# A change to a kernel

A Trainium2 kernel in raw Bass. Each change is traced through the code before it is run; then its result is given, and at the end why.

## The inputs

The reference program's inputs, by name, type and shape:

~~~text
x: float32 [4, 512, 256]
fside_16xSxS_0: float32 [16, 512, 512]
cond_64: float32 [4, 64]
mask_BxS_bk0: bool [4, 512]
mask_BxS_bf1: bool [4, 512]
L0_cond_g_in: float32 [256]
L0_cond_null_attn_bias: float32 [16]
L0_cond_Wq: float32 [256, 1024]
L0_cond_Wkv: float32 [256, 128]
L0_cond_Wo: float32 [1024, 256]
L0_cond_g_out: float32 [256]
L0_ffn_weight: float32 [256, 256]
L1_cond_g_norm: float32 [256]
L1_cond_Wq: float32 [256, 1024]
L1_cond_Wkv: float32 [256, 128]
L1_cond_q_scale: float32 [64]
L1_cond_k_scale: float32 [64]
L1_cond_null_attn_bias: float32 [16]
L1_cond_w0: float32 [1, 256]
L1_cond_b0: float32 [256]
L1_cond_g0: float32 [256]
L1_cond_w1: float32 [256, 256]
L1_cond_b1: float32 [256]
L1_cond_g1: float32 [256]
L1_cond_w2: float32 [256, 16]
L1_cond_b2: float32 [16]
L1_cond_Wout: float32 [1024, 256]
L1_cond_g_out: float32 [256]
L1_ffn_w_router: float32 [256, 8]
L1_ffn_w1: float32 [8, 256, 1024]
L1_ffn_w2: float32 [8, 1024, 256]
L1_ffn_bias: float32 [1, 1, 256]
L2_cond_wt: float32 [8, 256]
L2_cond_wg: float32 [8, 64]
L2_cond_w_gate: float32 [8, 256, 128]
L2_cond_w_up: float32 [8, 256, 128]
L2_cond_w_down: float32 [8, 128, 256]
L2_cond_sw_gate: float32 [256, 256]
L2_cond_sw_up: float32 [256, 256]
L2_cond_sw_down: float32 [256, 256]
L2_ffn_Wr: float32 [256, 8]
L2_ffn_W1: float32 [8, 256, 1024]
L2_ffn_W2: float32 [8, 1024, 256]
L3_cond_g_norm: float32 [256]
L3_cond_Wq: float32 [256, 1024]
L3_cond_Wkv: float32 [256, 128]
L3_cond_q_scale: float32 [64]
L3_cond_k_scale: float32 [64]
L3_cond_null_attn_bias: float32 [16]
L3_cond_w0: float32 [1, 256]
L3_cond_b0: float32 [256]
L3_cond_g0: float32 [256]
L3_cond_w1: float32 [256, 256]
L3_cond_b1: float32 [256]
L3_cond_g1: float32 [256]
L3_cond_w2: float32 [256, 16]
L3_cond_b2: float32 [16]
L3_cond_Wout: float32 [1024, 256]
L3_cond_g_out: float32 [256]
L3_ffn_gate_w: float32 [8, 256]
L3_ffn_w1: float32 [8, 256, 512]
L3_ffn_w2: float32 [8, 512, 256]
L3_ffn_w3: float32 [8, 256, 512]
~~~

## The kernel

This version passes the check below. Parts that the changes do not touch are left out, as marked.

~~~python
from contextlib import ExitStack, contextmanager
import concourse.bass as bass
from concourse import mybir
F32 = mybir.dt.float32
BF16 = mybir.dt.bfloat16
I32 = mybir.dt.int32
U8 = mybir.dt.uint8
ALU = mybir.AluOpType
ACT = mybir.ActivationFunctionType
AX = mybir.AxisListType
ds = bass.ds
P = 128
B, S, D = 4, 512, 256
# ... lines 14 to 17 left out
H, DH = 16, 64
# ... lines 19 to 23 left out
class Memory:
# ... lines 25 to 40 left out
    def sem(self, name):
        self.semaphores.append(self.nc.alloc_semaphore(name=f"{self.prefix}_{name}"))
        return self.semaphores[-1]
# ... lines 44 to 69 left out
def make_constants(nc, c, x):
    with ExitStack() as stack:
        m = Memory(nc, stack, "const")
        filled = m.sem("filled")
        done = m.sem("done")
# ... lines 75 to 91 left out
def relative_bias(nc, c, layers):
    with ExitStack() as stack:
# ... lines 94 to 106 left out
        loaded = [m.sem(f"loaded{j}") for j in J]
        rev_stored = [m.sem(f"rev_stored{j}") for j in J]
        names = "dist_made link mv_ready rooting rstd_ready pre_ready act_ready t_ready t_copied h_ready o_ready row_ready".split()
        (dist_made, link_s, mv_ready, rooting, rstd_ready, pre_ready, act_ready, t_ready, t_copied, h_ready, o_ready, row_ready) = (m.sem(x) for x in names)
# ... lines 111 to 218 left out
NULLS = 2 * DH + H
def attention_inputs(nc, c, l, w, cond, mask, stack, block):
# ... lines 221 to 224 left out
    wq = m.sb("wq", [P, KD, H * DH])
# ... lines 226 to 228 left out
    null_k, nsq, nn = m.sb("null_k", [P, DH]), m.sb("nsq", [P, DH]), m.sb("nn", [P, 1])
    qs, ks = m.sb("qs", [P, DH]), m.sb("ks", [P, DH])
    stats, mv = m.sb("stats", [P, B, QT, 6]), m.sb("mv", [P, B, QT, 2])
    xn = c.h
    kf, ksq, kn = m.sb("kf", [P, B, QT, DH]), m.sb("ksq", [P, QT, DH]), m.sb("kn", [P, B, QT])
    kdup = [m.sb(f"kdup{n}", [P, QT, 2, DH]) for n in range(2)]
    sq = [m.sb(f"sq{n}", [P, H, DH]) for n in range(2)]
    q_sb = [m.sb(f"q_sb{n}", [P, H, DH]) for n in range(4)] if cosine else None
# ... lines 237 to 241 left out
    (loaded, cleared, link_s, xn_ready, xt_ready, xt_copied, kv_ready, kv_read, kdup_ready, kt_ready, kt_copied, wn_ready) = (m.sem(s) for s in names)
    names = "mv_ready rooting rstd_ready null_summed null_floored null_root k_summed k_floored k_root q_summed q_floored q_root".split()
    (mv_ready, rooting, rstd_ready, null_summed, null_floored, null_root, k_summed, k_floored, k_root, q_summed, q_floored, q_root) = (m.sem(s) for s in names)
    names = "q_ready q_copied q_squared q_kept qt_ready qt_copied_a qt_copied_v nsn_scaled nsn_ready".split()
    (q_ready, q_copied, q_squared, q_kept, qt_ready, qt_copied_a, qt_copied_v, nsn_scaled, nsn_ready) = (m.sem(s) for s in names)
# ... lines 247 to 249 left out
    def _(sp):
# ... lines 251 to 255 left out
        sp.dma_start(wkv[:, :, 0:2 * DH], w["Wkv"].rearrange("(k p) n -> p k n", p=P)).then_inc(loaded, 16)
        sp.dma_start(wq[:], w["Wq"].rearrange("(k p) n -> p k n", p=P)).then_inc(loaded, 16)
        for n in range(2):
            sp.dma_start(mask_w[DH * n:DH * n + 1, :], mask.rearrange("b s -> (b s)").rearrange("(a n) -> a n", a=1)).then_inc(loaded, 16)
# ... lines 260 to 292 left out
    def _(dve):
# ... lines 294 to 298 left out
        def null_and_mask():
# ... lines 300 to 307 left out
            for n in range(2):
                at = slice(DH * n, DH * n + 1)
# ... lines 310 to 314 left out
            flat = wq[:].rearrange("p k (h d) -> p (k h) d", d=DH)
            pair = null_k[:].unsqueeze(1).to_broadcast([P, H, DH])
            for k in range(KD):
                link(nc.vector.scalar_tensor_tensor(out=sq[k][:], in0=flat[:, H * k:H * (k + 1), :], scalar=-1.0 if cosine else -DH ** -0.5, in1=pair,
                                                    op0=ALU.mult, op1=ALU.mult))
                nc.vector.tensor_reduce(wkv[:, k, 2 * DH:], sq[k][:], AX.X, ALU.add).then_inc(wn_ready, 1)
# ... lines 321 to 339 left out
        def keys(b):
            dve.wait_ge(kv_read, 3 * (b + 1))
            if cosine:
                dve.wait_ge(k_root, b + 1)
                link(nc.vector.tensor_tensor(kf[:, b, :, :], kf[:, b, :, :], kn[:, b, :].unsqueeze(2).to_broadcast([P, QT, DH]), ALU.mult))
            if b >= 2:
                dve.wait_ge(kt_ready, b - 1)
            for n in range(2):
                if cosine:
                    nc.vector.tensor_tensor(kdup[b % 2][:, :, n, :], kf[:, b, :, :], ks[:].unsqueeze(1).to_broadcast([P, QT, DH]), ALU.mult).then_inc(kdup_ready, 1)
                else:
                    nc.vector.tensor_scalar(kdup[b % 2][:, :, n, :], kf[:, b, :, :], DH ** -0.5, None, ALU.mult).then_inc(kdup_ready, 1)
# ... lines 352 to 354 left out
        def keep_q(t):
            dve.wait_ge(q_copied, t + 1)
            dve.wait_ge(q_root, t + 1)
            nc.vector.tensor_tensor(q_sb[t % 4][:], q_sb[t % 4][:], qn[:, t, :].unsqueeze(2).to_broadcast([P, H, DH]), ALU.mult).then_inc(q_kept, 1)
# ... lines 359 to 395 left out
    def _(a):
        def take_xt(b):
            a.wait_ge(xt_ready, b + 1)
            for k in range(KD):
                nc.scalar.activation(c.xt[:, k, S * b:S * (b + 1)], x_ps[:, k, :], ACT.Copy, scale=g[:, k:k + 1]).then_inc(xt_copied, 1)
        def take_kv(b):
            a.wait_ge(kv_ready, b + 1)
            kv = x_ps[:].rearrange("p k s -> p (k s)").rearrange("p (k s) -> p k s", k=KD)[:, :, 0:2 * NULLS].rearrange("p k (t n) -> p k t n", n=NULLS)
            nc.scalar.activation(kf[:, b, :, :].rearrange("p (k t) d -> p k t d", k=KD), kv[:, :, :, 0:DH], ACT.Copy).then_inc(kv_read, 1)
            nc.scalar.activation(c.v[:, QT * b:QT * (b + 1), :].rearrange("p (k t) d -> p k t d", k=KD), kv[:, :, :, DH:2 * DH], ACT.Copy).then_inc(kv_read, 1)
            nc.scalar.activation(c.nsn[:, b, :, :].rearrange("p (k t) d -> p k t d", k=KD), kv[:, :, :, 2 * DH:], ACT.Copy).then_inc(kv_read, 1)
        def take_kt(b):
            a.wait_ge(kt_ready, b + 1)
            nc.scalar.activation(c.kt[:, b, :], x_ps[:, 0, :], ACT.Copy).then_inc(kt_copied, 1)
        def take_q(t):
# ... lines 411 to 414 left out
            nc.scalar.activation(q_sb[t % 4][:].rearrange("p h d -> p (h d)"), flat, ACT.Copy).then_inc(q_copied, 1)
# ... lines 416 to 420 left out
        def turned_q(t):
            a.wait_ge(qt_ready, t + 1)
            nc.scalar.activation(c.qt[:, :, P * t:P * (t + 1)], qt_ps[:], ACT.Copy).then_inc(qt_copied_a, 1)
        def take_qt(n):
            b, i = wide_q[n]
            a.wait_ge(q_ready, n + 1)
            nc.scalar.activation(c.qt[:, i, S * b:S * (b + 1)], q_ps[n // 2 % 2][:, n % 2, :], ACT.Copy).then_inc(qt_copied_a, 1)
# ... lines 428 to 482 left out
                last = nc.tensor.transpose(x_ps[:, 0, t * P:(t + 1) * P], kdup[b % 2][:, t, :, :].rearrange("p n d -> p (n d)"), c.ident[:])
            last.then_inc(kt_ready, 1)
        def project_q(t):
            if t >= 2:
                pe.wait_ge(q_copied, t - 1)
                pe.wait_ge(q_squared, t - 1)
            for n in range(2):
                for k in range(KD):
                    last = nc.tensor.matmul(q_ps[t % 2][:, n, :], c.xt[:, k, P * t:P * (t + 1)], wq[:, k, S * n:S * (n + 1)], start=(k == 0), stop=(k == KD - 1))
            last.then_inc(q_ready, 1)
        def turn_q(t):
            pe.wait_ge(q_kept, t + 1)
            if t:
                pe.wait_ge(qt_copied_a, t)
            for i in range(HP):
                last = nc.tensor.transpose(qt_ps[:, i, :], q_sb[t % 4][:, 2 * i:2 * i + 2, :].rearrange("p h d -> p (h d)"), c.ident[:])
            last.then_inc(qt_ready, 1)
        def project_qt(n):
            b, i = wide_q[n]
            if n >= 4:
                pe.wait_ge(qt_copied_v if n % 2 else qt_copied_a, n // 2 - 1)
            for k in range(KD):
                last = nc.tensor.matmul(q_ps[n // 2 % 2][:, n % 2, :], wq[:, k, P * i:P * (i + 1)], c.xt[:, k, S * b:S * (b + 1)], start=(k == 0), stop=(k == KD - 1))
            last.then_inc(q_ready, 1)
        pe.wait_ge(loaded, 16 * n_loads)
        turn_x(0)
        for b in range(B):
            pe.wait_ge(xt_copied, KD * (b + 1))
            if cosine:
                for j in range(QT):
                    t = QT * b + j
                    project_q(t)
                    if j == 0:
                        project_kv(b)
                    if j == 2 and b + 1 < B:
                        turn_x(b + 1)
                    if j == 3:
                        turn_k(b)
                    if t >= 2:
                        turn_q(t - 2)
            else:
                for i in range(HP):
                    project_qt(HP * b + i)
                    if i == 1:
                        project_kv(b)
                    if i == 4 and b + 1 < B:
                        turn_x(b + 1)
                    if i == 7:
                        turn_k(b)
        if cosine:
            for t in (NT - 2, NT - 1):
                turn_q(t)
def rounds(engine, n, one):
    one(0, True, False)
    with engine.Fori(1, n - 1) as i:
        one(i, False, False)
    one(n - 1, False, True)
def counted(engine, value):
    return value if isinstance(value, int) else engine.to_reg(value)
def attention(nc, c, l, bias_of, causal_select):
    cosine = l != 0
    ORDER = (0, 3, 1, 2)
    NG = HP * QT
    NP = NG * B
    ROUND = QT * B
    LAG = 3
    with ExitStack() as stack:
        m = Memory(nc, stack, f"att{l}")
        if cosine:
            bias = [[m.sb(f"bias{n}{hh}", [P, S]) for hh in range(2)] for n in range(2)]
        else:
            bias = [[[m.sb(f"bias{n}{hh}{q}", [P, P * (q + 1)]) for q in range(QT)] for hh in range(2)] for n in range(2)]
        sc = [c.h[:, QT * n:QT * (n + 1), :].rearrange("p t d -> p (t d)").rearrange("p (h s) -> p h s", h=2) for n in range(4)]
        pr = [m.sb(f"pr{n}", [P, 2, S]) for n in range(3)]
        pt = [m.sb(f"pt{n}", [P, 2 * S]) for n in range(4)]
        nmax, rsum, rinv = (m.sb(x, [P, B, QT, H]) for x in ("nmax", "rsum", "rinv"))
        rexp = m.sb("rexp", [P, B, 2, DH])
        rb_sb = m.sb("rb_sb", [P, B, P])
        s_ps = [[m.ps(f"s_ps{n}{hh}", [P, S]) for hh in range(2)] for n in range(2)]
        pt_ps = m.ps("pt_ps", [P, 2, 2 * QT, DH])
# ... lines 563 to 585 stand in the diff
                sp.wait_ge(c.bands_stored, 32)
            for i in range(HP):
                if i >= 2:
                    sp.wait_ge(s_read, 2 * ROUND * (i - 1))
                if cosine:
                    for hh in range(2):
                        sp.dma_start(bias[i % 2][hh][:], bias_of(i, hh)).then_inc(bias_loaded[i % 2][0], 16)
                else:
                    for q in ORDER:
                        for hh in range(2):
                            sp.dma_start(bias[i % 2][hh][q][:], bias_of(i, hh, q)).then_inc(bias_loaded[i % 2][q], 16)
        @block.gpsimd
        def _(pool):
            def select(i, q):
                if causal_select:
                    pool.wait_ge(bias_loaded[i % 2][q], 32 * (i // 2 + 1))
                    for hh in range(2):
                        diag = bias[i % 2][hh][q][:, P * q:P * (q + 1)]
                        pool.affine_select(out=diag, in_=diag, compare_op=ALU.is_ge, fill=NEG, base=0,
                                           pattern=[[-1, P]], channel_multiplier=1).then_inc(bias_ready, 1)
            for q in ORDER[0:2]:
                select(0, q)
            for G in range(NG):
                if G + 2 < NG:
                    i, q, _ = steps[B * (G + 2)]
                    select(i, q)
                pool.wait_ge(s_read, 2 * B * (G + 1))
                pool.tensor_tensor(group_ap(c.p_null, G), group_ap(nmax, G), group_ap(c.nsn, G), ALU.subtract).then_inc(null_less, 1)
                pool.wait_ge(null_ready, G + 1)
                pool.wait_ge(p_ready, 2 * B * (G + 1))
                pool.tensor_tensor(group_ap(rsum, G), group_ap(rsum, G), group_ap(c.p_null, G), ALU.add).then_inc(sum_ready, 1)
                pool.wait_ge(rinv_ready, G + 1)
                if G:
                    pool.wait_ge(rb_ready, G)
                pool.tensor_copy(rexp[:], group_ap(rinv, G).unsqueeze(3).to_broadcast([P, B, 2, DH])).then_inc(rexp_ready, 1)
                pool.tensor_tensor(group_ap(c.p_null, G), group_ap(c.p_null, G), group_ap(rinv, G), ALU.mult).then_inc(null_out, 1)
            pool.wait_ge(null_out, NG)
        @block.vector
        def _(dve):
            def largest(p):
                i, q, b = steps[p]
                n = P * (q + 1)
                if p % B == 0:
                    if causal_select:
                        dve.wait_ge(bias_ready, 2 * (p // B + 1))
                    elif p % ROUND == 0:
                        dve.wait_ge(bias_loaded[i % 2][0], 32 * (i // 2 + 1))
                for hh in range(2):
                    h = 2 * i + hh
                    dve.wait_ge(s_ready, 2 * p + hh + 1)
                    if p >= 4:
                        dve.wait_ge(p_ready, 2 * (p - 4) + hh + 1)
# ... lines 638 to 647 stand in the diff
            def put_out(G):
                i, q, _ = steps[B * G]
                dve.wait_ge(rb_copied, G + 1)
                dve.wait_ge(pv_done, B * (G + 1))
                nc.vector.tensor_tensor(c.out_t[:, i, :].rearrange("p (b q s) -> p b q s", b=B, q=QT)[:, :, q, :],
                                        o_ps[:], rb_sb[:], ALU.mult).then_inc(out_ready, 1)
            largest(0)
# ... lines 655 to 661 stand in the diff
                if p % B == 2 and p > B:
                    put_out(p // B - 1)
            dve.wait_ge(out_ready, NG)
        @block.scalar
        def _(a):
            def exponentials(p):
                i, q, b = steps[p]
                n = P * (q + 1)
                for hh in range(2):
# ... lines 671 to 687 stand in the diff
                    a.wait_ge(out_ready, G)
                nc.scalar.activation(rb_sb[:], rb_ps[:], ACT.Copy).then_inc(rb_copied, 1)
            for p in range(NP + 4):
                if p < NP:
# ... lines 692 to 698 stand in the diff
        @block.tensor
        def _(pe):
            def scores(p):
                i, q, b = steps[p]
                n = P * (q + 1)
                tok = slice(S * b + P * q, S * b + P * (q + 1))
                for hh in range(2):
                    d = slice(DH * hh, DH * (hh + 1))
                    if p >= 2:
                        pe.wait_ge(s_read, 2 * (p - 2) + hh + 1)
                    nc.tensor.matmul(s_ps[p % 2][hh][:, 0:n], c.ones_b[d, :], c.kmask[d, b, 0:n], start=True, stop=False)
                for hh in range(2):
                    d = slice(DH * hh, DH * (hh + 1))
                    nc.tensor.matmul(s_ps[p % 2][hh][:, 0:n], c.qt[d, i, tok], c.kt[d, b, 0:n], start=False, stop=True).then_inc(s_ready, 1)
# ... lines 713 to 719 stand in the diff
                        for n in range(2):
# ... lines 721 to 727 stand in the diff
                    pe.wait_ge(rb_copied, G)
                for b in range(B):
                    last = nc.tensor.transpose(rb_ps[:, b, :], rexp[:, b, :, :].rearrange("p n d -> p (n d)"), c.ident[:])
# ... lines 731 to 737 stand in the diff
                    for hh in range(2):
                        last = nc.tensor.matmul(o_ps[DH * hh:DH * (hh + 1), b, :], c.v[:, QT * b + kb, :],
                                                pt[p % 4][:, P * ((q + 1) * hh + kb):P * ((q + 1) * hh + kb + 1)], start=(kb == 0), stop=(kb == q))
                last.then_inc(pv_done, 1)
            scores(0)
            scores(1)
            for p in range(NP + 4):
                if p + 2 < NP:
                    scores(p + 2)
                if p < NP:
                    turn(p)
                if p % B == 1 and p > B:
                    turn_sums(p // B - 1)
                if LAG <= p < NP + LAG:
                    values(p - LAG)
def attention_output(nc, c, l, w_out, g_out, cond, later, stack, block):
    m = Memory(nc, stack, f"out{l}")
    wo = m.sb("wo", [P, HP, D])
    g = m.sb("g", [P, D])
    null_v = m.sb("null_v", [P, 1])
    null_cols = m.sb("null_cols", [P, HP, H])
    null_w = m.sb("null_w", [H, D])
    pn_t = m.sb("pn_t", [H, 2, S])
    yn = m.sb("yn", [P, 2, QT, D])
    stats, mv = m.sb("stats", [P, QT, 6]), m.sb("mv", [P, QT, 2])
    y_ps = [m.ps(f"y_ps{n}", [P, QT, D]) for n in range(2)]
    two_banks = m.ps("two_banks", [P, KD, S])
    pn_ps, nw_ps = two_banks[:, 0, :], two_banks[:, 1, 0:D]
    loaded, cleared, cols_ready, nw_ready, nw_copied = (m.sem(x) for x in ("loaded", "cleared", "cols_ready", "nw_ready", "nw_copied"))
    pn_ready, pn_copied, y_ready, yn_ready, h_ready, link_s = (m.sem(x) for x in ("pn_ready", "pn_copied", "y_ready", "yn_ready", "h_ready", "link"))
    mv_ready, rooting, rstd_ready = m.sem("mv_ready"), m.sem("rooting"), m.sem("rstd_ready")
    @block.sync
    def _(sp):
        sp.dma_start(wo[:], w_out.rearrange("(c p) n -> p c n", p=P)).then_inc(loaded, 16)
        sp.dma_start(g[:], row(g_out)).then_inc(loaded, 16)
        for n in range(2):
            sp.dma_start(null_v[DH * n:DH * (n + 1), :], cond[1:2, :].rearrange("a d -> d a")).then_inc(loaded, 16)
        for dst, src, semaphore in later:
            sp.dma_start(dst, src).then_inc(semaphore, 16)
    @block.gpsimd
    def _(pool):
        pool.memset(null_cols[:], 0.0).then_inc(cleared, 1)
        pool.wait_ge(loaded, 64)
        for b in range(B):
            pool.wait_ge(mv_ready, QT * (b + 1))
            inverse_root(pool, c, mv[:, :, 1], ALU.add, EPS, rooting, b + 1, rstd_ready)
            pool.wait_ge(yn_ready, QT * (b + 1))
            pool.tensor_tensor(c.h[:, QT * b:QT * (b + 1), :], yn[:, b % 2, :, :], g[:].unsqueeze(1).to_broadcast([P, QT, D]),
                               ALU.mult).then_inc(h_ready, 1)
        pool.wait_ge(h_ready, B)
    @block.scalar
    def _(a):
        a.wait_ge(nw_ready, 1)
        nc.scalar.activation(null_w[:], nw_ps[0:H, :], ACT.Copy).then_inc(nw_copied, 1)
        for b in range(B):
            a.wait_ge(pn_ready, b + 1)
            if b >= 2:
                a.wait_ge(y_ready, b - 1)
            nc.scalar.activation(pn_t[:, b % 2, :], pn_ps[0:H, :], ACT.Copy).then_inc(pn_copied, 1)
    @block.vector
    def _(dve):
        linked = [0]
        def link(ins):
            linked[0] += 1
            ins.then_inc(link_s, 1)
            dve.wait_ge(link_s, linked[0])
        dve.wait_ge(loaded, 64)
        dve.wait_ge(cleared, 1)
        flat = null_cols[:].rearrange("p c h -> p (c h)")
        for n in range(2):
            rows = slice(DH * n, DH * (n + 1))
            nc.vector.tensor_copy(flat[rows, n:n + (H + 2) * (HP - 1) + 1:H + 2], null_v[rows, :].to_broadcast([DH, HP])).then_inc(cols_ready, 1)
        for b in range(B):
            dve.wait_ge(y_ready, b + 1)
            for t in range(QT):
                nc.vector.bn_stats(stats[:, t, :], y_ps[b % 2][:, t, :]).then_inc(link_s, 1)
            linked[0] += QT
            dve.wait_ge(link_s, linked[0])
            for t in range(QT):
                nc.vector.bn_aggr(mv[:, t, :], stats[:, t, :]).then_inc(mv_ready, 1)
# ... lines 818 to 848 left out
class TernaryLinear:
    def __init__(self, nc, c, weight, stack):
# ... lines 851 to 856 left out
        names = "loaded part_ready sum_ready w_ready wt_ready wt_copied ht_ready ht_copied y_ready x_ready link".split()
        (self.loaded, self.part_ready, self.sum_ready, self.w_ready, self.wt_ready, self.wt_copied, self.ht_ready, self.ht_copied,
         self.y_ready, self.x_ready, self.link_s) = (m.sem(x) for x in names)
    def prepare(self, block):
# ... lines 861 to 866 left out
        def _(dve):
# ... lines 868 to 874 left out
            dve.wait_ge(self.sum_ready, 1)
# ... lines 876 to 881 left out
        def _(pe):
            pe.wait_ge(self.part_ready, 1)
            nc.tensor.matmul(self.s_ps[:], c.ones_f[:], part[:], start=True, stop=True).then_inc(self.sum_ready, 1)
    def apply(self, block, h_ready, h_ps, y_ps, y_read):
# ... lines 886 to 894 left out
        def _(a):
            a.wait_ge(self.wt_ready, 1)
            for k in range(KD):
                nc.scalar.activation(w_t[:, k, :], h_ps[:, k, 0:D], ACT.Copy).then_inc(self.wt_copied, 1)
            for b in range(B):
# ... lines 900 to 902 left out
                for k in range(KD):
                    nc.scalar.activation(h_t[:, b % 2, k, :], h_ps[:, k, :], ACT.Copy).then_inc(self.ht_copied, 1)
# ... lines 905 to 932 left out
def shared(nc, stack):
# ... lines 934 to 936 left out
    c.before, c.ones_b = m.sb("before", [P, P], BF16), m.sb("ones_b", [P, P], BF16)
# ... lines 938 to 940 left out
    c.x_loaded, c.bands_stored, c.rows_cleared = m.sem("x_loaded"), m.sem("bands_stored"), m.sem("rows_cleared")
    return c
def attention_memory(nc, stack, c, l):
    m = Memory(nc, stack, f"mem{l}")
    c.kt = m.sb("kt", [P, B, S])
    c.v = m.sb("v", [P, NT, DH])
# ... lines 947 to 960 left out
def route(nc, c, mx, src, w_router, sorted_rows, r, ahead, stack, block, after=None, beside=None, cond=None, w_cond=None):
# ... lines 962 to 964 left out
    g_t, wg_t = m.sb("g_t", [DH, B]), m.sb("wg_t", [DH, E])
# ... lines 966 to 983 left out
    (loaded, iota_ready, iota_f, wt_ready, wr_ready, xt_ready, xt_copied, logits_ready, lg_ready, exp_ready, sel_ready, rank_ready,
     pos_ready, link_s) = (m.sem(x) for x in names)
# ... lines 986 to 1016 left out
    def _(a):
        if mx.by_rows:
            a.wait_ge(wt_ready, 1)
            nc.scalar.activation(wr[:], w_ps, ACT.Copy).then_inc(wr_ready, 1)
        for b in range(B):
            for k in range(KD):
                a.wait_ge(xt_ready, KD * b + k + 1)
                nc.scalar.activation(c.xt[:, k, S * b:S * (b + 1)], x_ps[k][:], ACT.Copy).then_inc(xt_copied, 1)
# ... lines 1025 to 1029 left out
    def _(pe):
# ... lines 1031 to 1035 left out
        for b in range(B + 1):
# ... lines 1037 to 1045 left out
            if b >= 1:
# ... lines 1047 to 1051 left out
                for t in range(QT * (b - 1), QT * b):
# ... lines 1053 to 1055 left out
                    if cond is not None:
                        last = nc.tensor.matmul(l_ps[:, t, :], g_t[:, b - 1:b].to_broadcast([DH, P]), wg_t[:], start=False, stop=True)
# ... lines 1058 to 1140 left out
class CapacityWeights:
    def __init__(self, nc, stack, mx, w1, w2):
# ... lines 1143 to 1145 left out
        self.w1_loaded, self.w2_loaded = ([m.sem(f"{x}_loaded{n}") for n in range(2)] for x in ("w1", "w2"))
# ... lines 1147 to 1150 left out
def experts_by_capacity(nc, c, mx, cw, sorted_rows, expert_rows, r, func, bias=None):
# ... lines 1152 to 1154 left out
    with ExitStack() as stack:
# ... lines 1156 to 1163 left out
        xs_loaded = [m.sem(f"xs_loaded{n}") for n in range(2)]
        bias_sb = m.sb("bias", [P, D]) if bias is not None else None
        names = "xt_ready xt_copied h_ready hid_ready y_ready y_copied bias_loaded prepared".split()
        (xt_ready, xt_copied, h_ready, hid_ready, y_ready, y_copied, bias_loaded, prepared) = (m.sem(x) for x in names)
# ... lines 1168 to 1280 left out
class TileWeights:
    def __init__(self, nc, stack, mx, weights):
# ... lines 1283 to 1287 left out
        self.loaded = m.sem("loaded")
        self.loads = [(t[:], w.rearrange("e (k p) f -> p (e k) f", p=P), self.loaded)
                      for t, w in zip((self.wa, self.wb, self.wd), weights)]
def experts_by_tile(nc, c, mx, tw, sorted_rows, expert_rows, r):
# ... lines 1292 to 1295 left out
    with ExitStack() as stack:
# ... lines 1297 to 1309 left out
        xs_loaded = [m.sem(f"xs_loaded{n}") for n in range(G)]
# ... lines 1311 to 1313 left out
        (xt_ready, xt_copied, ab_ready, act_ready, lin_ready, hid_ready, ht_ready, ht_copied, y_ready, y_copied) = (m.sem(x) for x in names)
# ... lines 1315 to 1318 left out
        def _(sp):
# ... lines 1320 to 1323 left out
            with sp.Fori(0, R - 1) as i:
                for n in range(G):
                    turned = sp.to_reg(i * G + n + 1)
                    sp.wait_ge(xt_ready, 1)
                    sp.wait_ge(xt_ready, turned)
# ... lines 1329 to 1382 left out
        def _(a):
            def one(i, first, last):
                for n in range(G + (2 if last else 0)):
                    if n < G:
# ... lines 1387 to 1391 left out
                        nc.scalar.activation(act[n % 2][:], a_ps[n % 2][:, 0:F], ACT.Copy if mx.gate else ACT.Silu).then_inc(act_ready, 1)
                    if n < G + 1 and not (first and n < 1):
# ... lines 1394 to 1397 left out
                        nc.scalar.activation(hid_t[v % 2][:], t_ps[:], ACT.Copy).then_inc(ht_copied, 1)
                    if not (first and n < 2):
# ... lines 1400 to 1403 left out
                        nc.scalar.activation(ys[v % G][:], y_ps[v % 2][:], ACT.Copy).then_inc(y_copied, 1)
# ... lines 1405 to 1429 left out
def combine(nc, c, mx, expert_rows, r, start, dst, stack, block, rows=None):
# ... lines 1431 to 1433 left out
    cleared, added = m.sem("cleared"), m.sem("added")
# ... lines 1435 to 1458 left out
class SharedExpert:
    def __init__(self, nc, c, w_gate, w_up, w_down, stack):
# ... lines 1461 to 1469 left out
        (self.loaded, self.gu_ready, self.act_ready, self.lin_ready, self.hid_ready, self.ht_ready, self.ht_copied, self.y_ready,
         self.h_ready) = (m.sem(x) for x in names)
# ... lines 1472 to 1501 left out
    def scalar(self, a):
        nc = self.nc
        for t in range(NT + 2):
            if t < NT:
# ... lines 1506 to 1508 left out
                nc.scalar.activation(self.act[t % 2][:], self.gu_ps[t % 2][:, 0, :], ACT.Copy).then_inc(self.act_ready, 1)
            if 1 <= t <= NT:
# ... lines 1511 to 1513 left out
                nc.scalar.activation(self.hid_t[(t - 1) % 2][:], self.t_ps[:], ACT.Copy).then_inc(self.ht_copied, 1)
# ... lines 1515 to 1538 left out
def clear_rows(nc, c, rows):
    with ExitStack() as stack:
        m = Memory(nc, stack, "clr")
        zeroed = m.sem("zeroed")
# ... lines 1543 to 1557 left out
def build(nc, d, out):
# ... lines 1559 to 1569 left out
    with ExitStack() as stack:
# ... lines 1571 to 1631 left out
        with ExitStack() as inner:
# ... lines 1633 to 1637 left out
            with stage(nc) as (stack, block):
                added, per_tile = combine(nc, c, f3, done, r, c.x, c.x, stack, block)
                out_stored = Memory(nc, stack, "end").sem("out_stored")
# ... lines 1641 to 1663 left out
~~~

## The check

Each version is built for the chip and then run in the instruction-level simulator with its race detector on. The run must end, and the outputs must be finite and agree with the reference within bounds. A version can fail by a data race, a semaphore race, a deadlock, NaN or inf, wrong values, a read of memory that it has not written, or a refusal by the build. The simulator fills memory that was never written with NaN and refuses most reads of bytes that still belong to an earlier tile. The race detector takes semaphore waits and drains, with what follows from them, as order. Queue order serves between TensorE's matmuls and transposes, except in the row-tile case below; on another engine it does not order a compute instruction's write after an earlier compute instruction's read, whatever the distance. It also counts as data races, when nothing orders them, two engines on one PSUM bank and 32-partition quadrant, reads included; two matmuls from different row tiles of one tiling mode into one bank and quadrant; and two Pool instructions in which different Q7 cores both read or both write the same 16 partitions, the cores being counted from each operand's start partition. A wait on an engine's compute instruction covers its earlier compute instructions. Most reads of SBUF or PSUM bytes last written under another tensor's name are refused, padding included.

## Change 1, to the kernel above

~~~diff
--- before.py
+++ after.py
@@ -563,23 +563,21 @@
         o_ps = m.ps("o_ps", [P, B, P])
         rb_ps = m.ps("rb_ps", [P, B, P])
         bias_loaded = [[m.sem(f"bias_loaded{n}{q}") for q in range(1 if cosine else QT)] for n in range(2)]
-        names = ("bias_ready s_ready s_read p_ready pt_ready pt_copied pv_done null_less null_ready sum_ready rinv_ready rexp_ready "
+        names = ("bias_ready s_ready s_read p_ready pv_done null_less null_ready sum_ready rinv_ready rexp_ready "
                  "rb_ready rb_copied out_ready null_out").split()
-        (bias_ready, s_ready, s_read, p_ready, pt_ready, pt_copied, pv_done, null_less, null_ready, sum_ready, rinv_ready, rexp_ready,
+        (bias_ready, s_ready, s_read, p_ready, pv_done, null_less, null_ready, sum_ready, rinv_ready, rexp_ready,
          rb_ready, rb_copied, out_ready, null_out) = (m.sem(x) for x in names)
         block = stack.enter_context(nc.Block())
+        pt_ready, pt_copied = ([m.sem(f"{x}{n}") for n in range(2)] for x in ("pt_ready", "pt_copied"))
         steps = [(i, q, b) for i in range(HP) for q in ORDER for b in range(B)]
         def bias_ap(i, q, hh):
             return bias[i % 2][hh][:, P * (QT - 1 - q):S] if cosine else bias[i % 2][hh][q][:]
-        def turned(p):
+        def turned(p, n):
             blocks = 2 * (steps[p][1] + 1)
-            return (pt[p % 4][:, 0:P * blocks].rearrange("p (c n s) -> p c n s", n=2, s=DH),
-                    pt_ps[:, :, 0:blocks, :].rearrange("p n c s -> p c n s"))
+            return pt[p % 4][:, 0:P * blocks].rearrange("p (c n s) -> p c n s", n=2, s=DH)[:, :, n, :], pt_ps[:, n, 0:blocks, :]
         def group_ap(tile, G):
             i, q, _ = steps[B * G]
             return tile[:, :, q, 2 * i:2 * i + 2]
-        def taken_by_vector(p):
-            return steps[p][1] == 0 or p % 2 == 1
         @block.sync
         def _(sp):
             if cosine:
@@ -638,10 +636,10 @@
                     nc.vector.tensor_tensor_reduce(sc[p % 4][:, hh, 0:n], s_ps[p % 2][hh][:, 0:n], bias_ap(i, q, hh), -1.0, c.nsn[:, b, q, h:h + 1],
                                                    ALU.add, ALU.min, nmax[:, b, q, h:h + 1]).then_inc(s_read, 1)
             def take_pt(p):
-                dve.wait_ge(pt_ready, 2 * (p + 1))
+                dve.wait_ge(pt_ready[1], p + 1)
                 if p >= 4:
                     dve.wait_ge(pv_done, p - 3)
-                nc.vector.tensor_copy(*turned(p)).then_inc(pt_copied, 1)
+                nc.vector.tensor_copy(*turned(p, 1)).then_inc(pt_copied[1], 1)
             def invert(G):
                 dve.wait_ge(sum_ready, G + 1)
                 nc.vector.reciprocal(group_ap(rinv, G), group_ap(rsum, G)).then_inc(rinv_ready, 1)
@@ -655,7 +653,7 @@
             for p in range(NP + 4):
                 if p + 1 < NP:
                     largest(p + 1)
-                if 1 <= p <= NP and taken_by_vector(p - 1):
+                if 1 <= p <= NP:
                     take_pt(p - 1)
                 if p % B == 0 and p:
                     invert(p // B - 1)
@@ -671,17 +669,18 @@
                     h = 2 * i + hh
                     a.wait_ge(s_read, 2 * p + hh + 1)
                     if p >= 3 and hh == 0:
-                        a.wait_ge(pt_ready, 2 * (p - 2))
+                        for half in range(2):
+                            a.wait_ge(pt_ready[half], p - 2)
                     nc.scalar.activation(pr[p % 3][:, hh, 0:n], sc[p % 4][:, hh, 0:n], ACT.Exp, scale=-1.0, bias=nmax[:, b, q, h:h + 1],
                                          accum_out=rsum[:, b, q, h:h + 1]).then_inc(p_ready, 1)
             def null_keys(G):
                 a.wait_ge(null_less, G + 1)
                 nc.scalar.activation(group_ap(c.p_null, G), group_ap(c.p_null, G), ACT.Exp).then_inc(null_ready, 1)
             def take_pt(p):
-                a.wait_ge(pt_ready, 2 * (p + 1))
+                a.wait_ge(pt_ready[0], p + 1)
                 if p >= 4:
                     a.wait_ge(pv_done, p - 3)
-                nc.scalar.activation(*turned(p), ACT.Copy).then_inc(pt_copied, 1)
+                nc.scalar.activation(*turned(p, 0), ACT.Copy).then_inc(pt_copied[0], 1)
             def take_rb(G):
                 a.wait_ge(rb_ready, G + 1)
                 if G:
@@ -692,7 +691,7 @@
                     exponentials(p)
                 if p < NP and p % B == B - 1:
                     null_keys(p // B)
-                if 1 <= p <= NP and not taken_by_vector(p - 1):
+                if 1 <= p <= NP:
                     take_pt(p - 1)
                 if p % B == 2 and p > B:
                     take_rb(p // B - 1)
@@ -713,7 +712,8 @@
             def turn(p):
                 q = steps[p][1]
                 if p:
-                    pe.wait_ge(pt_copied, p)
+                    for n in range(2):
+                        pe.wait_ge(pt_copied[n], p)
                 for hh in range(2):
                     pe.wait_ge(p_ready, 2 * p + hh + 1)
                     for kb in range(q + 1):
@@ -721,7 +721,7 @@
                             d = slice(DH * n, DH * (n + 1))
                             last = nc.tensor.transpose(pt_ps[:, n, (q + 1) * hh + kb, :], pr[p % 3][d, hh, P * kb:P * (kb + 1)], c.ident[d, d])
                             if hh == 1 and kb == q:
-                                last.then_inc(pt_ready, 1)
+                                last.then_inc(pt_ready[n], 1)
             def turn_sums(G):
                 pe.wait_ge(rexp_ready, G + 1)
                 if G:
@@ -731,7 +731,8 @@
                 last.then_inc(rb_ready, 1)
             def values(p):
                 _, q, b = steps[p]
-                pe.wait_ge(pt_copied, p + 1)
+                for n in range(2):
+                    pe.wait_ge(pt_copied[n], p + 1)
                 if b == 0 and p:
                     pe.wait_ge(out_ready, p // B)
                 for kb in range(q + 1):
~~~

### Trace

1. The diff, hunk by hunk.
- Hunk 1: `pt_ready` and `pt_copied` become lists of two semaphores, allocated after `nc.Block()` is entered. `turned(p, n)` returns half `n` of `pt[p % 4]` and `pt_ps[:, n, 0:blocks, :]`. `taken_by_vector` is removed.
- Hunk 2: VectorE `take_pt` waits on `pt_ready[1] >= p + 1`, copies half 1, increments `pt_copied[1]`.
- Hunk 3: VectorE runs `take_pt` on every step.
- Hunk 4: `exponentials` waits on both `pt_ready[half] >= p - 2`. ScalarE `take_pt` waits on `pt_ready[0]`, copies half 0, increments `pt_copied[0]`.
- Hunk 5: ScalarE runs `take_pt` on every step.
- Hunks 6 and 7: `turn` waits on both `pt_copied[n] >= p`; the last transpose of half `n` increments `pt_ready[n]`.
- Hunk 8: `values` waits on both `pt_copied[n] >= p + 1`.

2. Constants. The definitions of QT, HP and KD are left out. QT = 4 follows from `ORDER = (0, 3, 1, 2)`, HP = 8 from the head pairs `2 * i + hh` over H = 16. So NG = 32 and NP = 128. The semaphore count grows by two per call of `attention`. The body of `Memory`, beyond `sem`, is left out; `sem` calls `alloc_semaphore` with `pt_ready0`, `pt_ready1`, `pt_copied0`, `pt_copied1` behind the prefix, all distinct, and appends each to `self.semaphores`. Nothing printed ties the allocation to a place before the block.

3. Banks. Do ScalarE and VectorE now read one PSUM bank together? `pt_ps` is `[P, 2, 2 * QT, DH]`. Half `n` holds 8 × 64 = 512 elements. The default dtype of `m.ps` is left out; `s_ps` of `[P, S]` is a plain matmul output with no dtype given, and the Trainium skill, "PSUM — Partial Sum Buffer", gives fp32 for such outputs on trn2. So a half is 2048 bytes, one bank. The total agrees: `s_ps` 4 banks, `pt_ps` 2, `o_ps` 4 × 128 × 4 = 2048 bytes, `rb_ps` the same, 8 banks in all. Every tensor is a whole number of banks and PSUM is full, so `pt_ps` starts on a bank edge. ScalarE reads only the bank of n = 0, VectorE only that of n = 1.

4. TensorE writes against those reads. In `turn`, half `n` reads partitions `DH * n` to `DH * (n + 1)` of `pr` and writes `pt_ps[:, n, ...]`: two row tiles, one bank each. The issue order ends with (hh = 1, kb = q, n = 0), then (hh = 1, kb = q, n = 1). ScalarE is released by the first of these while the second may still be writing. That write goes to bank n = 1, which ScalarE never touches. All earlier writes to bank n = 0 are covered, since a wait on an engine's compute instruction covers its earlier compute instructions. VectorE waits on the final transpose of the turn, which covers everything in it.

5. Counts of `pt_ready[n]`. Each rises once per `turn(p)`, to p + 1. `take_pt(0)` needs 1, `take_pt(64)` needs 65, `take_pt(127)` needs 128, and `turn` runs for p = 0..127. Can a later increment meet the wait instead? `turn(p + 1)` starts only after `pt_copied[n] >= p + 1` for both n, so increment p + 2 follows both copies of step p. Each semaphore has a single incrementing engine.

6. Counts of `pt_copied[n]`. Each engine calls `take_pt(p - 1)` for p = 1..128, giving 128 increments each. `turn(1)` needs 1 on both, `turn(127)` needs 127; the bank overwrite follows both reads. `values(0)` needs 1, `values(127)` at loop trip 130 needs 128. All are reachable, and value p + 1 names exactly the copy of step p.

7. Contents of `pt`. For q = 0, blocks = 2; the destination view is `[P, 2, 2, 64]`, half `n` is `[P, 2, 64]`, matching `pt_ps[:, n, 0:2, :]`. For q = 3, both are `[P, 8, 64]`. Block c, half n lands at columns 128c + 64n to 128c + 64n + 63, where the old combined copy put it. The two engines write disjoint columns, and together all of `0:P * blocks`. `values` reads block `(q + 1) * hh + kb`, at most 2q + 1 = blocks − 1, after both copies. The operands are strided views on 128 partitions, PSUM source and SBUF destination, legal for both engines.

8. Reuse of `pt[p % 4]`. `take_pt(4)` overwrites slot 0, last read by `values(0)`. Both engines keep `wait_ge(pv_done, p - 3)`, here 1. `values(0)` itself followed both copies of step 0, so a step with larger q writing columns that either engine wrote four steps earlier is ordered through that chain.

9. Reuse of `pr[p % 3]`. `exponentials(3)` overwrites the slot read by `turn(0)`. It waits for `pt_ready[0] >= 1` and `pt_ready[1] >= 1`. The second covers every transpose of `turn(0)`. At p = 127 the value is 125, the count after `turn(124)`, and 124 % 3 = 127 % 3 = 1.

10. Deadlock from the added copies. TensorE trip p: `scores(p + 2)`, `turn(p)`, `turn_sums`, `values(p - 3)`. ScalarE trip p: `exponentials(p)`, `null_keys`, `take_pt(p - 1)`, `take_rb`. VectorE trip p: `largest(p + 1)`, `take_pt(p - 1)`, `invert`, `put_out`.
- `take_pt(p - 1)` needs `turn(p - 1)` and `values(p - 5)`, from TensorE trips p − 1 and p − 2.
- TensorE trip p − 1 needs `largest(p - 1)` (VectorE trip p − 2), `exponentials(p - 1)`, and `take_pt(p - 2)` on both engines (their trip p − 1). All stand ahead of `take_pt(p - 1)` in their queues.
- `values(4)` at TensorE trip 7 needs `out_ready >= 1`, from `put_out(0)` at VectorE trip 6. Ahead of it stand `largest(7)`, needing `scores(7)` of TensorE trip 5, and `take_pt(5)`, needing `turn(5)`.
- `turn_sums(0)` at TensorE trip 5 needs `invert(0)` at VectorE trip 4, behind `take_pt(3)`, which needs only `turn(3)`. `null_keys(0)` at ScalarE trip 3 precedes it.
- `take_rb(0)` at ScalarE trip 6 sits behind `take_pt(5)`, which needs `turn(5)`, issued before `turn_sums(0)`.
- Tail: `invert(31)` at trip 128, `turn_sums(31)` at 129, `take_rb(31)` at 130, `values(127)` at 130, `put_out(31)` at 130 needing `pv_done >= 128`. `values(127)` has b = 3 and does not wait on `out_ready`.

Every wait points to an earlier position, so no cycle forms.

11. Waits lost with `taken_by_vector`. None: ScalarE and VectorE now each run `take_pt`, with its waits, on every step. The neighbours of the new copies touch, among others, `pr`, `sc`, `s_ps`, `rb_ps`, `o_ps` and `rinv`, none of these sharing bytes or a bank with `pt` or `pt_ps`. The last copies are covered by `values(127)`, then `put_out(31)` and `dve.wait_ge(out_ready, NG)`.

12. Weighing. No fault was found. The riskiest new access is ScalarE reading `pt_ps[:, 0, ...]` while TensorE finishes half 1 and VectorE reads it. It is closed by the shape `[P, 2, 2 * QT, DH]`, one bank per half, together with `last.then_inc(pt_ready[n], 1)`. The residual doubt is the allocation of four semaphores inside the block, where the printed lines show no obstacle. The version is expected to pass.

Verdict before the run: it passes the check (chance of passing: 88 in 100).

### Result

The version passed the check. It also gave the right result on a Trainium2 chip.

## Why change 1 passed

A near version produced NaN or inf:

~~~text
NonfiniteError: att0_pt_ps has 27648 nan elements, 42.1875%
~~~

From that version to this one:

~~~diff
--- before.py
+++ after.py
@@ -670,6 +670,6 @@
                     a.wait_ge(s_read, 2 * p + hh + 1)
                     if p >= 3 and hh == 0:
-                        for n in range(2):
-                            a.wait_ge(pt_ready[n], p - 2)
+                        for half in range(2):
+                            a.wait_ge(pt_ready[half], p - 2)
                     nc.scalar.activation(pr[p % 3][:, hh, 0:n], sc[p % 4][:, hh, 0:n], ACT.Exp, scale=-1.0, bias=nmax[:, b, q, h:h + 1],
                                          accum_out=rsum[:, b, q, h:h + 1]).then_inc(p_ready, 1)
~~~

The version holds because the loop added to `exponentials` has its own name: `for half in range(2):`. That function sets `n = P * (q + 1)` once, before the `hh` loop, and slices `pr[p % 3][:, hh, 0:n]` and `sc[p % 4][:, hh, 0:n]` after the waits. The deciding rule is Python's own: a `for` loop rebinds its variable in the enclosing function.

The near version wrote `for n in range(2):`, which leaves `n` at 1. From p = 3 on, both heads' Exp write one column of `pr` per step. The semaphore counts stay the same.

The message fits step p = 5, likely, as it names no step. Steps 0 to 3 have q = 0, so `pr` holds columns 0:128 only. Steps 4 and 5 have q = 3, and `turn(5)` transposes 512 columns per head. Exp never wrote blocks kb = 1, 2, 3 of that `pr` buffer, so NaN can reach up to 6 of the 8 blocks in each half of `pt_ps`, wherever no earlier tile had written those bytes either. One half holds 128 × 8 × 64 = 65536 elements, and 27648 / 65536 is the message's 42.1875%. Six blocks would be 6 × 128 × 64 = 49152 NaN elements in either half, more than the message's 27648. The printed lines do not explain the smaller count, nor tell which half, and so which engine's read, the message refers to.

The trace in hindsight. Steps 3 to 6 decided the forecast: one bank per half of `pt_ps`, 8 banks in all, 128 increments on each new semaphore. Step 9 checked the values of the new waits in `exponentials`, but never tested whether the loop's name collides with the width `n`, which is the risk the near version shows. Steps 2 and 3 rested on left-out lines: QT, HP, the body of `Memory` and the default dtype of `m.ps`. The pass is consistent with those readings, and it settles the doubt of step 12 about allocating four semaphores after `nc.Block()` is entered. The separate chip run shows a right result there too.

To carry over. When a change adds a small `for` loop of waits inside an engine function, check that its variable does not rebind a name used afterwards in a slice, such as the width `n` in `0:n`. The semaphore counts still balance while the instruction writes too few columns.
